# Final MLP of the second GNN layer: output bias moved into the residual, PE/DVE pipeline over node groups re-staggered, start-up step count and unused objects trimmed

A Trainium2 kernel in raw Bass, reviewed for correctness before it was run.

## The reference

~~~python
import numpy as np
import jax
import jax.numpy as jnp
def _softmax(x, axis=-1):
    return jax.nn.softmax(x, axis=axis)
def _gelu(x):
    return jax.nn.gelu(x, approximate=True)
def _silu(x):
    return jax.nn.silu(x)
def _sigmoid(x):
    return jax.nn.sigmoid(x)
def _layernorm(x, axis=-1, eps=1e-05):
    m = jnp.mean(x, axis=axis, keepdims=True)
    v = jnp.var(x, axis=axis, keepdims=True)
    return (x - m) / jnp.sqrt(v + eps)
def _scatter_add(tgt, idx, src, axis=0):
    return tgt.at[idx].add(src)
def _segment_sum(src, seg, n):
    return jax.ops.segment_sum(src, seg, n)
kernel_name = 'mk_gnn_preln_d2_gnn_r8_a18b32'
def setup_inputs(seed: int=0):
    np.random.seed(seed)
    _w = jnp.asarray
    def _rec_inputs():
        import jax
        import jax.numpy as jnp
        _gk = jax.random.key(seed)
        x = -0.0005121 + 1.001 * jax.random.normal(jax.random.fold_in(_gk, 1), (6250, 64), jnp.float32)
        src = jax.random.randint(jax.random.fold_in(_gk, 2), (200000,), 0, 6250, jnp.int32)
        dst = jax.random.randint(jax.random.fold_in(_gk, 3), (200000,), 0, 6250, jnp.int32)
        _o = jnp.argsort(dst, stable=True)
        src = src[_o]
        dst = dst[_o]
        edge_attr_16 = 0.000254156 + 0.999948 * jax.random.normal(jax.random.fold_in(_gk, 11), (200000, 16), jnp.float32)
        return (x, src, dst, edge_attr_16)
    x, src, dst, edge_attr_16 = _rec_inputs()
    def _L0_gnn_setup():
        import jax, jax.numpy as jnp
        import numpy as np
        N = 6250
        E = 100000
        D = 64
        EDGE_DIM = 16
        L = 3
        MSG_IN = 2 * D + EDGE_DIM
        UPD_IN = D + D
        key = jax.random.key(seed)
        ks = jax.random.split(key, 8)
        x = jax.random.normal(ks[0], (N, D), dtype=jnp.float32)
        edge_index = jax.random.randint(ks[1], (2, E), 0, N, dtype=jnp.int64)
        edge_attr = jax.random.normal(ks[2], (E, EDGE_DIM), dtype=jnp.float32)
        sc_m = 1.0 / np.sqrt(MSG_IN)
        sc_u = 1.0 / np.sqrt(UPD_IN)
        msg_w = jax.random.uniform(ks[3], (L, MSG_IN, D), jnp.float32, -sc_m, sc_m)
        msg_b = jax.random.uniform(ks[4], (L, D), jnp.float32, -sc_m, sc_m)
        upd_w = jax.random.uniform(ks[5], (L, UPD_IN, D), jnp.float32, -sc_u, sc_u)
        upd_b = jax.random.uniform(ks[6], (L, D), jnp.float32, -sc_u, sc_u)
        return {'x': x, 'edge_index': edge_index, 'edge_attr': edge_attr, 'msg_w': msg_w, 'msg_b': msg_b, 'upd_w': upd_w, 'upd_b': upd_b}
    _L0_gnn_all = _L0_gnn_setup()
    _L0_gnn_in = {k: v for k, v in _L0_gnn_all.items() if k in ('msg_w', 'msg_b', 'upd_w', 'upd_b')}
    del _L0_gnn_all
    def _L1_gnn_setup():
        import jax, jax.numpy as jnp
        import numpy as np
        EPS = 1e-07
        key = jax.random.key(seed)
        ks = jax.random.split(key, 6)
        N, E, D, H = (6250, 100000, 64, 128)
        x = jax.random.normal(ks[0], (N, D), dtype=jnp.float32)
        edge_index = jax.random.randint(ks[1], (2, E), 0, N, dtype=jnp.int64)
        W1 = jax.random.normal(ks[2], (D, H), dtype=jnp.float32) * (1.0 / np.sqrt(D))
        b1 = jnp.zeros((H,), dtype=jnp.float32)
        W2 = jax.random.normal(ks[3], (H, D), dtype=jnp.float32) * (1.0 / np.sqrt(H))
        b2 = jnp.zeros((D,), dtype=jnp.float32)
        t = jnp.ones((1,), dtype=jnp.float32)
        return {'x': x, 'edge_index': edge_index, 'W1': W1, 'b1': b1, 'W2': W2, 'b2': b2, 't': t}
    _L1_gnn_all = _L1_gnn_setup()
    _L1_gnn_in = {k: v for k, v in _L1_gnn_all.items() if k in ('W1', 'b1', 'W2', 'b2', 't')}
    del _L1_gnn_all
    return {'x': x, 'src': src, 'dst': dst, 'edge_attr_16': edge_attr_16, 'L0_gnn_msg_w': _L0_gnn_in['msg_w'], 'L0_gnn_msg_b': _L0_gnn_in['msg_b'], 'L0_gnn_upd_w': _L0_gnn_in['upd_w'], 'L0_gnn_upd_b': _L0_gnn_in['upd_b'], 'L1_gnn_W1': _L1_gnn_in['W1'], 'L1_gnn_b1': _L1_gnn_in['b1'], 'L1_gnn_W2': _L1_gnn_in['W2'], 'L1_gnn_b2': _L1_gnn_in['b2'], 'L1_gnn_t': _L1_gnn_in['t']}
def reference(x, src, dst, edge_attr_16, L0_gnn_msg_w, L0_gnn_msg_b, L0_gnn_upd_w, L0_gnn_upd_b, L1_gnn_W1, L1_gnn_b1, L1_gnn_W2, L1_gnn_b2, L1_gnn_t):
    import jax
    import jax.numpy as jnp
    def _L0_gnn_ref(x, edge_index, edge_attr, msg_w, msg_b, upd_w, upd_b):
        import jax, jax.numpy as jnp
        import numpy as np
        N = 6250
        E = 100000
        D = 64
        EDGE_DIM = 16
        L = 3
        MSG_IN = 2 * D + EDGE_DIM
        UPD_IN = D + D
        src = edge_index[0]
        dst = edge_index[1]
        n = x.shape[0]
        num_layers = msg_w.shape[0]
        for l in range(num_layers):
            x_i = x[dst]
            x_j = x[src]
            m_in = jnp.concatenate([x_i, x_j, edge_attr], axis=1)
            m = jax.nn.relu(m_in @ msg_w[l] + msg_b[l])
            agg = jax.ops.segment_sum(m, dst, num_segments=n)
            u_in = jnp.concatenate([x, agg], axis=1)
            x = jax.nn.relu(u_in @ upd_w[l] + upd_b[l])
        return x
    def _L1_gnn_ref(x, edge_index, W1, b1, W2, b2, t):
        import jax, jax.numpy as jnp
        import numpy as np
        EPS = 1e-07
        N = x.shape[0]
        src, dst = (edge_index[0], edge_index[1])
        msg = jax.nn.relu(x[src]) + EPS
        logits = msg * t
        seg_max = jax.ops.segment_max(logits, dst, num_segments=N)
        seg_max = jnp.where(jnp.isfinite(seg_max), seg_max, 0.0)
        e = jnp.exp(logits - seg_max[dst])
        denom = jax.ops.segment_sum(e, dst, num_segments=N)
        w = e / denom[dst]
        agg = jax.ops.segment_sum(msg * w, dst, num_segments=N)
        out = agg + x
        h = jax.nn.relu(out @ W1 + b1)
        return h @ W2 + b2
    edge_index = jnp.stack([src, dst])
    h = jnp.maximum(_layernorm(x, axis=-1), 0.0)
    x = x + _L0_gnn_ref(h, edge_index, edge_attr_16, L0_gnn_msg_w, L0_gnn_msg_b, L0_gnn_upd_w, L0_gnn_upd_b)
    h = jnp.maximum(_layernorm(x, axis=-1), 0.0)
    x = x + _L1_gnn_ref(h, edge_index, L1_gnn_W1, L1_gnn_b1, L1_gnn_W2, L1_gnn_b2, L1_gnn_t)
    return x
_drawn_inputs = setup_inputs
def setup_inputs(seed=0):
    import zlib
    import numpy as np
    out = dict(_drawn_inputs(seed))
    spreads = {'L1_gnn_b1': (0.0, 2.0), 'L1_gnn_b2': (0.0, 0.8)}
    factors = {'L0_gnn_upd_b': 3.138}
    for name, (base, spread) in spreads.items():
        noise = np.random.default_rng([zlib.crc32(name.encode()), seed]).standard_normal(out[name].shape)
        drawn = base * np.exp(spread * noise) if base else spread * noise
        out[name] = jnp.asarray(drawn.astype(out[name].dtype))
    for name, factor in factors.items():
        out[name] = (out[name] * factor).astype(out[name].dtype)
    return out
~~~

## The kernel before

This version passed the check below.

Parts that the change does not touch are left out, as marked.

~~~python
from contextlib import ExitStack
import concourse.bass as bass
from concourse import mybir
P = 128
N = 6250
D = 64
ED = 16
E = 200000
LAYERS = 3
H1 = 128
NT = -(-N // P)
NP = NT * P
K = 4
UE = P * K
TURNS = -(-E // (2 * UE * 4))
UNITS = 4 * TURNS
HALF = UNITS * UE
EP = 2 * HALF
ROW = 256
ROWS = EP // ROW
KEEP_W = EP // P
GROUPS = [(c, min(4, NT - c)) for c in range(0, NT, 4)]
NG = len(GROUPS)
START_ROWS = EP + NP
ZW = START_ROWS * D // P // 64
CLEARS = 32
FIRST_COPY = 16
assert FIRST_COPY + NG <= CLEARS and 3 * NG <= NT
EPS_LN = 1e-5
EPS_MSG = 1e-7
FAR = 1.0e38
WEIGHTS_CLEAR = 5
CREDIT = 4
F32 = mybir.dt.float32
I32 = mybir.dt.int32
U8 = mybir.dt.uint8
ALU = mybir.AluOpType
ACT = mybir.ActivationFunctionType
AX = mybir.AxisListType
assert START_ROWS * D == P * 64 * ZW and ZW <= 2 * 2 * K * 2 * D
def done(w):
    return w + 1 + CREDIT
def freed(w, slots):
    return w - slots + 1 + CREDIT
def build(nc, x, src, dst, dst_before, dst_last, attr, msg_w, msg_b, upd_w, upd_b, w1, b1, w2, b2, t, out):
    with ExitStack() as ctx:
        def sb(name, shape, dt=F32):
            return ctx.enter_context(nc.sbuf_tensor(name, shape, dt))
        def ps(name):
            return [ctx.enter_context(nc.psum_tensor(f"{name}{i}", [P, 512], F32)) for i in range(2)]
        def sem(name):
            return ctx.enter_context(nc.semaphore(name))
        table = nc.dram_tensor("table", (NP, D), F32).ap()
        start_rows = nc.dram_tensor("start_rows", (START_ROWS, D), F32).ap()
        sums = nc.dram_tensor("sums", (EP, D), F32).ap()
        numden = nc.dram_tensor("numden", (EP, 2 * D), F32).ap()
        maxima = nc.dram_tensor("maxima", (2 * D, HALF), F32).ap()
        keep_d = nc.dram_tensor("keep_d", (EP,), U8).ap()
        bounds_d = nc.dram_tensor("bounds_d", (NP + 1,), F32).ap()
# ... lines 60 to 62 left out
        ab = big[:, :].rearrange("p (c f) -> p c f", c=NT)
        res = sb("res", [P, NT, D])
        G = sb("G", [P, 4, K, 2, D])
        V = sb("V", [P, 2, K, 2, D])
        At = sb("At", [2 * ED, 2, UE])
        So = sb("So", [P, 2, 2 * K * 2 * D])
        afill = sb("afill", [P, 2, UE])
        pre = sb("pre", [P, 2, UE])
        m = sb("m", [P, 2, UE])
        sT = sb("sT", [P, 2, UE])
        idx = sb("idx", [P, 4, 2 * K], I32)
        wtab = sb("wtab", [D, 3 * D])
        wc = sb("wc", [2 * ED, 2 * D])
        wu = sb("wu", [2 * D, D])
        mb_all = sb("mb_all", [P, 2 * D])
        ub_col = sb("ub_col", [D, 1])
        w1_sb = sb("w1_sb", [D, H1])
        w2_sb = sb("w2_sb", [H1, D])
        b1_col = sb("b1_col", [H1, 1])
        b2_row = sb("b2_row", [1, D])
        t_col = sb("t_col", [P, 1])
        ident = sb("ident", [P, P])
        ones = sb("ones", [1, P])
        def row_wide(tile):
            return tile[:, :, :].rearrange("p r e -> p (r e)")[:, 0:ROWS]
        node_i = sb("node_i", [P, NT], I32)
        node_f = sb("node_f", [P, NT])
        row_f = sb("row_f", [P, NT])
        row_i = sb("row_i", [P, NT], I32)
        upto = sb("upto", [P, NT])
        before = sb("before", [P, NT])
        has = sb("has", [P, NT])
        cross = sb("cross", [P, NT])
        tmp = sb("tmp", [P, NT])
        start_i = sb("start_i", [P, NT], I32)
        end_i = sb("end_i", [P, NT], I32)
        seam_part = sb("seam_part", [P, 3])
        seam_all = sb("seam_all", [P, 3])
        seam_i = sb("seam_i", [P, 3], I32)
        seam_row = sb("seam_row", [P, D])
        seam_sum = sb("seam_sum", [P, D])
# ... lines 104 to 108 left out
        zero_col = sb("zero_col", [1, 1])
        psN, psB, psV, psS = ps("psN"), ps("psB"), ps("psV"), ps("psS")
        HB = NT * D
        def run_max(r, a, b):
# ... lines 113 to 117 left out
        def weighted(r):
            return big[:, r * HB + 2064:r * HB + 2064 + UE]
        psM = psB + psN
        def update_columns(g):
            return V[:, g % 2].rearrange("p k h f -> p (k h f)")
        def table_columns(g):
            return afill[:, g % 2, :]
        def table_bank(g, c):
            return (psS, psV)[c // 2][g % 2]
        def after(i, j):
            return (i, j + 1) if j < 3 else (i + 1, 0)
# ... lines 129 to 136 left out
        ids_ready = sem("ids_ready")
        v_step = sem("v_step")
        rows_found = sem("rows_found")
        row_got = [sem(f"row_got{i}") for i in range(4)]
# ... lines 141 to 155 left out
        upd_weights_in = sem("upd_weights_in")
        mlp_loaded = sem("mlp_loaded")
        tab_turned = sem("tab_turned")
        tab_copied = sem("tab_copied")
# ... lines 160 to 180 left out
        s_stored = [sem(f"s_stored{j}") for j in range(2)]
        reset = sem("reset")
        agg_got = [sem(f"agg_got{g}") for g in range(NG)]
        seam_loaded = sem("seam_loaded")
        seam_spread = sem("seam_spread")
        masked = sem("masked")
        agg_ready = sem("agg_ready")
        upd_turned = sem("upd_turned")
        upd_copied = sem("upd_copied")
        upd_mult = sem("upd_mult")
        x_kept = sem("x_kept")
        identity_copied = sem("identity_copied")
        msg_ready = sem("msg_ready")
        logit_ready = sem("logit_ready")
        pen_ready = sem("pen_ready")
        carry_ready = sem("carry_ready")
        max_ready = sem("max_ready")
        fall_ready = sem("fall_ready")
        ln_step = sem("ln_step")
        diff_ready = sem("diff_ready")
        exp_ready = sem("exp_ready")
        weighted_ready = sem("weighted_ready")
        den_ready = sem("den_ready")
        max_stored = [sem(f"max_stored{j}") for j in range(2)]
        seam_parts_in = sem("seam_parts_in")
        seam_joined = sem("seam_joined")
        seam_patched = sem("seam_patched")
        res_ready = sem("res_ready")
        seam_diff = sem("seam_diff")
        seam_exp = sem("seam_exp")
        fin_turned = sem("fin_turned")
        fin_copied = sem("fin_copied")
        fin_hidden = sem("fin_hidden")
        fin_relu = sem("fin_relu")
        fin_mult = sem("fin_mult")
        fin_done = sem("fin_done")
        out_stored = sem("out_stored")
        first = [s_stored[0], s_stored[1], max_stored[0]] + [s_stored[0], s_stored[1], max_stored[1]]
# ... lines 219 to 233 left out
            return tile.rearrange("c (p k) -> c k p", k=K)[:, k, :]
        def all_cleared(eng):
            for s, value in clear_marks[2:6] + clear_marks[-3:]:
                eng.wait_ge(s, value)
        block = ctx.enter_context(nc.Block())
        @block.sync
        def _(sp):
            def table_weights(l):
                sp.dma_start(wtab[:, 0:D], msg_w[l, 0:D, :]).then_inc(table_weights_in, 16)
                sp.dma_start(wtab[:, D:2 * D], msg_w[l, D:2 * D, :]).then_inc(table_weights_in, 16)
                sp.dma_start(mb_all[:, 0:D], msg_b[bass.ds(l, 1), :].broadcast_to([P, D])).then_inc(table_weights_in, 16)
            sp.dma_start(big[:, 0:KEEP_W].bitcast(I32), dst.rearrange("(p e) -> p e", p=P)).then_inc(dst_loaded, 16)
            sp.dma_start(big[:, 2048:2048 + KEEP_W].bitcast(I32), dst_before.rearrange("(p e) -> p e", p=P)).then_inc(dst_loaded, 16)
            sp.dma_start(row_wide(pre).bitcast(I32), dst_last.partition_broadcast(P)).then_inc(last_loaded, 16)
            sp.dma_start(res[:, :, :], x_v).then_inc(x_loaded, 16)
            sp.dma_start(w1_sb[:, :], w1).then_inc(mlp_loaded, 16)
            sp.dma_start(w2_sb[:, :], w2).then_inc(mlp_loaded, 16)
            sp.dma_start(b1_col[:, :], b1.rearrange("(p a) -> p a", a=1)).then_inc(mlp_loaded, 16)
            sp.dma_start(b2_row[:, :], b2.rearrange("(a n) -> a n", a=1)).then_inc(mlp_loaded, 16)
            sp.dma_start(t_col[:, :], t.partition_broadcast(P)).then_inc(mlp_loaded, 16)
            sp.wait_ge(v_step, WEIGHTS_CLEAR)
            table_weights(0)
            sp.wait_ge(keep_ready, 1)
            sp.dma_start(keep_d.rearrange("(p e) -> p e", p=P), big[:, 4096:4096 + KEEP_W // 4].bitcast(U8)).then_inc(keep_stored, 16)
            sp.wait_ge(keep_stored, 16)
            sp.wait_ge(v_step, 1)
            sp.dma_start(bounds_d[0:1].rearrange("(a b) -> a b", a=1), zero_col[:, :]).then_inc(bounds_stored, 16)
            sp.wait_ge(upto_ready, 1)
            sp.dma_start(bounds_d[1:NP + 1].rearrange("(p c) -> p c", p=P), upto[:, :]).then_inc(bounds_stored, 16)
            sp.wait_ge(bounds_stored, 32)
            sp.dma_start(before[:, :], bounds_d[0:NP].rearrange("(p c) -> p c", p=P)).then_inc(bounds_loaded, 16)
            def load_idx(w, i, j):
                sp.wait_ge(b_ready, freed(w, 4))
                sp.dma_start(idx[:, j, :], src_u[i * 4 + j]).then_inc(idx_ready[j], 16)
            def round_edges(l):
                sp.wait_ge(tab_mult, l * NG + NG)
                sp.dma_start(wc[0:ED, 0:D], msg_w[l, 2 * D:2 * D + ED, :]).then_inc(edge_weights_in, 16)
                sp.dma_start(wc[ED:2 * ED, D:2 * D], msg_w[l, 2 * D:2 * D + ED, :]).then_inc(edge_weights_in, 16)
                sp.dma_start(wu[:, :], upd_w[l, :, :]).then_inc(upd_weights_in, 16)
                sp.dma_start(ub_col[:, :], upd_b[bass.ds(l, 1), :].rearrange("a f -> f a")).then_inc(upd_weights_in, 16)
                for g, (c0, n) in enumerate(GROUPS):
                    sp.wait_ge(ab_ready, l * NG + g + 1)
                    sp.dma_start(table_v[:, c0:c0 + n, :], ab[:, c0:c0 + n, D:2 * D]).then_inc(table_stored, 16)
# ... lines 277 to 290 left out
                for r in range(2):
                    sp.wait_ge(s_stored[r], l * (64 * TURNS) + (64 * TURNS + 32))
                sp.dma_start(seam_sum[:, :], sums[HALF - 1, :].partition_broadcast(P)).then_inc(seam_loaded, 16)
            all_cleared(sp)
            for h in range(2):
                for q in range(4):
                    a, w = q * (HALF // 4), HALF // 4
                    sp.dma_start(keep[D * h:D * h + D, a:a + w],
                                 keep_d[h * HALF + a:h * HALF + a + w].partition_broadcast(D)).then_inc(keep_loaded, 16)
            with sp.Fori(0, LAYERS - 1) as l:
                round_edges(l)
            round_edges(LAYERS - 1)
            for g, (c0, n) in enumerate(GROUPS):
                sp.wait_ge(msg_ready, g + 1)
                sp.dma_start(table_v[:, c0:c0 + n, :], ab[:, c0:c0 + n, 0:D]).then_inc(table_stored, 16)
# ... lines 306 to 308 left out
            W = (LAYERS + 1) * UNITS
# ... lines 310 to 316 left out
            sp.dma_start(seam_max[:, 0, :], maxima[0:D, HALF - 1:HALF].rearrange("f a -> a f"),
                         allow_slow_non_contiguous=True).then_inc(seam_parts_in, 16)
            sp.dma_start(seam_max[:, 1, :], maxima[D:2 * D, bass.ds(column, 1)].rearrange("f a -> a f"),
                         allow_slow_non_contiguous=True).then_inc(seam_parts_in, 16)
            sp.wait_ge(seam_joined, 1)
            sp.dma_start(last_row, seam_part1).then_inc(seam_patched, 16)
            for g, (c, n) in enumerate(GROUPS):
                sp.wait_ge(fin_done, g + 1)
                sp.dma_start(out_v[:, c:c + n, :], res[:, c:c + n, :]).then_inc(out_stored, 16)
            sp.wait_ge(out_stored, 16 * NG)
        @block.gpsimd
        def _(pool):
# ... lines 329 to 387 left out
            W = (LAYERS + 1) * UNITS
# ... lines 389 to 398 left out
        def _(act):
# ... lines 400 to 415 left out
            for q in range(CLEARS):
                if q >= 3:
                    act.wait_ge(*clear_marks[q - 3])
                act.dma_start(clear_v[:, 2 * q:2 * q + 2, :], zeros.broadcast_to([P, 2, ZW])).then_inc(clear_marks[q][0], 16)
                if q == FIRST_COPY - 1:
                    act.wait_ge(var_ready, 1)
# ... lines 422 to 446 left out
            def keep_rows(l, g):
                c0, n = GROUPS[g]
                act.wait_ge(ab_ready, l * NG + (NG + g + 1))
                for a in range(0, n, 2):
                    b = min(2, n - a)
                    ins = nc.scalar.activation(
                        nodes[:, c0 + a:c0 + a + b, 0:D],
                        table_bank(g, a)[:, 0:3 * D * b].rearrange("p (c f) -> p c f", c=b)[:, :, 2 * D:3 * D], ACT.Copy)
                ins.then_inc(x_kept, 1)
            with act.Fori(0, LAYERS - 1) as l:
                round_edges(l)
# ... lines 458 to 465 left out
            for s in range(NG + 2):
# ... lines 467 to 470 left out
                if s >= 2:
                    c0, n = GROUPS[s - 2]
                    act.wait_ge(var_ready, s)
                    nc.scalar.activation(std[:, c0:c0 + n], var[:, c0:c0 + n], ACT.Sqrt).then_inc(std_ready, 1)
            act.wait_ge(mlp_loaded, 80)
            def front(i, j):
                v, r = i * 4 + j, j % 2
# ... lines 478 to 488 left out
            def back(i, j):
# ... lines 490 to 494 left out
                for q, bank in ((0, psS[r]), (1, psV[r])):
                    ins = nc.scalar.activation(rows[:, q], bank[:, :].rearrange("p (k h f) -> p k h f", k=K, h=2), ACT.Copy)
                ins.then_inc(so_ready, 1)
                act.wait_ge(so_ready, done(w))
                for h in range(2):
                    act.dma_start(numden_u[h, v], So[:, r, h * K * 2 * D:(h + 1) * K * 2 * D]).then_inc(s_stored[r], 16)
            def turn(i, first=False, last=False):
                for j in range(4):
                    if not (last and j == 3):
# ... lines 504 to 507 left out
            front(0, 0)
            turn(0, first=True)
            with act.Fori(1, TURNS - 1) as i:
                turn(i)
            turn(TURNS - 1, last=True)
            back(TURNS - 1, 3)
            act.wait_ge(seam_diff, 1)
            nc.scalar.activation(seam_f, seam_max, ACT.Exp).then_inc(seam_exp, 1)
            for g, (c0, n) in enumerate(GROUPS):
                columns(fin_turned, fin_copied, psN, update_columns, 0, g, fin_hidden)
                act.wait_ge(fin_hidden, g + 1)
                if g >= 2:
                    act.wait_ge(fin_mult, g - 1)
                nc.scalar.activation(m[:, g % 2, 0:n * P], psB[g % 2][:, 0:n * P], ACT.Relu, bias=b1_col[:, 0:1])\
                    .then_inc(fin_relu, 1)
        @block.tensor
        def _(pe):
            for s in (v_turned, b_ready, s_turned):
                pe.sem_inc(s, CREDIT)
            pe.wait_ge(consts_ready, 1)
            def turn_nodes(turned, copied, bank, base, g):
                c0, n = GROUPS[g]
                if g >= 2:
                    pe.wait_ge(copied, base + g - 1)
                for c in range(n):
                    ins = pe.transpose(bank[g % 2][:, c * P:(c + 1) * P], nodes[:, c0 + c, :], ident[:, :])
                ins.then_inc(turned, 1)
            def make_table(base, g, last=False):
                pe.wait_ge(tab_copied, base + g + 1)
                if last:
                    if g >= 2:
                        pe.wait_ge(res_ready, g - 1)
                elif g >= 2:
                    pe.wait_ge(ab_ready, base + g - 1)
                    if not isinstance(base, int):
                        pe.wait_ge(x_kept, base + (g - 1 - NG))
                for c in range(GROUPS[g][1]):
                    x_t = table_columns(g)[0:D, c * P:(c + 1) * P]
                    if last:
                        ins = pe.matmul(psS[g % 2][:, c * D:(c + 1) * D], x_t, ident[0:D, 0:D], start=True, stop=True)
                    else:
                        ins = pe.matmul(table_bank(g, c)[:, c % 2 * 3 * D:(c % 2 + 1) * 3 * D], x_t, wtab[:, :],
                                        start=True, stop=True)
                ins.then_inc(tab_mult, 1)
            def update(l, g):
                n = GROUPS[g][1]
                pe.wait_ge(upd_copied, l * NG + g + 1)
                if g >= 2:
                    pe.wait_ge(tab_copied, l * NG + (NG + g - 1))
                pe.matmul(psB[g % 2][0:D, 0:n * P], wu[:, :], update_columns(g)[:, 0:n * P], start=True, stop=True)\
                    .then_inc(upd_mult, 1)
            pe.wait_ge(h_ready, 1)
            pe.wait_ge(v_step, WEIGHTS_CLEAR)
            pe.wait_ge(table_weights_in, 48)
            pe.wait_ge(identity_copied, 1)
            for s in range(NG + 1):
                if s < NG:
                    turn_nodes(tab_turned, tab_copied, psN, 0, s)
                if s >= 1:
                    make_table(0, s - 1)
            def round_edges(l):
                pe.wait_ge(edge_weights_in, l * 32 + 32)
                pe.wait_ge(ab_ready, l * NG + NG)
                pe.sem_inc(pe_turn, 1)
                with pe.Fori(0, TURNS) as i:
                    for j in range(4):
                        w, r = (l * TURNS + i) * 4 + j, j % 2
                        pe.wait_ge(v_ready[r], (w - j) * 16 + 32 * (j // 2) + 32)
                        pe.wait_ge(filled, freed(w, 2))
                        for k in range(K):
                            ins = pe.transpose(by_k(psV[r][:, :], k), V[:, r, k].rearrange("p h f -> p (h f)"), ident[:, :])
                        ins.then_inc(v_turned, 1)
                        pe.wait_ge(attr_ready[r], (w - j) * 8 + 16 * (j // 2) + 16)
                        pe.wait_ge(pre_ready, freed(w, 2))
                        pe.matmul(psB[r][:, :], wc[:, :], At[:, r, :], start=True, stop=False)
                        pe.wait_ge(gathered[j], (w - j) * 32 + 128)
                        for k in range(K):
                            ins = pe.matmul(by_k(psB[r][:, :], k), G[:, j, k].rearrange("p h f -> p (h f)"), ident[:, :],
                                            start=False, stop=(k == K - 1))
                        ins.then_inc(b_ready, 1)
                        pe.wait_ge(s_ready, done(w))
                        pe.wait_ge(so_ready, freed(w, 2))
                        for k in range(K):
                            ins = pe.transpose(psS[r][:, k * P:(k + 1) * P], by_k(sT[:, r, :], k), ident[:, :])
                        ins.then_inc(s_turned, 1)
            with pe.Fori(0, LAYERS - 1) as l:
                round_edges(l)
                for s in range(NG + 2):
                    if s < NG:
                        pe.wait_ge(agg_ready, l * NG + s + 1)
                        turn_nodes(upd_turned, upd_copied, psN, l * NG, s)
                    if s == 1:
                        pe.wait_ge(upd_weights_in, l * 32 + 32)
# ... lines 601 to 609 left out
            for s in range(NG + 2):
                if s < NG:
                    pe.wait_ge(agg_ready, (LAYERS - 1) * NG + s + 1)
                    turn_nodes(upd_turned, upd_copied, psN, (LAYERS - 1) * NG, s)
                if 1 <= s < NG + 1:
                    update(LAYERS - 1, s - 1)
                if s >= 2:
                    make_table(LAYERS * NG, s - 2, last=True)
            pe.wait_ge(res_ready, NG)
            def front(i, j):
# ... lines 620 to 623 left out
                for k in range(K):
                    ins = pe.transpose(by_k(psM[j][:, :], k), G[:, j, k].rearrange("p h f -> p (h f)"), ident[:, :])
                ins.then_inc(b_ready, 1)
            def back(i, j):
                w, r = i * 4 + j + LAYERS * UNITS, j % 2
                pe.wait_ge(s_ready, done(w))
                pe.wait_ge(so_ready, freed(w, 2))
                for tile, bank in ((sT, psS[r]), (afill, psV[r])):
                    for k in range(K):
                        ins = pe.transpose(bank[:, k * P:(k + 1) * P], by_k(tile[:, r, :], k), ident[:, :])
                ins.then_inc(s_turned, 1)
            def turn(i, last=False):
                for j in range(4):
                    if not (last and j >= 2):
                        front(*after(*after(i, j)))
                    back(i, j)
            front(0, 0)
            front(0, 1)
            with pe.Fori(0, TURNS - 1) as i:
                turn(i)
            turn(TURNS - 1, last=True)
            pe.wait_ge(mlp_loaded, 80)
            for g, (c0, n) in enumerate(GROUPS):
                if g == 0:
                    pe.wait_ge(agg_ready, LAYERS * NG + 1)
                    turn_nodes(fin_turned, fin_copied, psN, 0, 0)
                if g + 1 < NG:
                    pe.wait_ge(agg_ready, LAYERS * NG + g + 2)
                    turn_nodes(fin_turned, fin_copied, psN, 0, g + 1)
                pe.wait_ge(fin_copied, g + 1)
                if g >= 2:
                    pe.wait_ge(fin_relu, g - 1)
                pe.matmul(psB[g % 2][:, 0:n * P], w1_sb[:, :], update_columns(g)[0:D, 0:n * P], start=True, stop=True)\
                    .then_inc(fin_hidden, 1)
                pe.wait_ge(fin_relu, g + 1)
                if g >= 2:
                    pe.wait_ge(fin_done, g - 1)
                for c in range(n):
                    o = psV[g % 2][:, c * D:(c + 1) * D]
                    pe.matmul(o, m[:, g % 2, c * P:(c + 1) * P], w2_sb[:, :], start=True, stop=False)
                    ins = pe.matmul(o, ones[0:1, :], b2_row[0:1, :], start=False, stop=True)
                ins.then_inc(fin_mult, 1)
        @block.vector
        def _(dve):
            steps = [0]
            def step(ins):
                steps[0] += 1
                ins.then_inc(v_step, 1)
                dve.wait_ge(v_step, steps[0])
            step(nc.vector.memset(zero_col[:, :], 0.0))
            step(nc.vector.memset(ones[:, :], 1.0))
            step(nc.vector.memset(sT[:, :, :], 1.0))
            step(nc.vector.memset(mb_all[:, :], 0.0))
            step(nc.vector.memset(wc[:, :], 0.0))
            nc.vector.memset(So[:, :, :], 0.0).then_inc(zero_ready, 1)
            for s in (filled, pre_ready, s_ready, carry_ready, max_ready, fall_ready, diff_ready, weighted_ready, den_ready):
                dve.sem_inc(s, CREDIT)
            dve.wait_ge(dst_loaded, 32)
            nc.vector.tensor_tensor(big[:, 4096:4096 + KEEP_W // 4].bitcast(U8), big[:, 0:KEEP_W].bitcast(I32),
                                    big[:, 2048:2048 + KEEP_W].bitcast(I32), ALU.is_equal).then_inc(keep_ready, 1)
            dve.wait_ge(ids_ready, 2)
            step(nc.vector.tensor_copy(node_f[:, :], node_i[:, :]))
            dve.wait_ge(last_loaded, 16)
            for c in range(NT):
                ins = nc.vector.scalar_tensor_tensor(
                    out=row_wide(m), in0=row_wide(pre).bitcast(I32), scalar=node_f[:, c:c + 1], in1=row_wide(sT),
                    op0=ALU.is_le, op1=ALU.mult, accum_out=row_f[:, c:c + 1])
                step(ins)
            step(nc.vector.tensor_scalar(row_f[:, :], row_f[:, :], float(ROWS - 1), None, ALU.min))
            nc.vector.tensor_copy(row_i[:, :], row_f[:, :]).then_inc(rows_found, 1)
            def layer_norm(last):
                def wide(a):
                    return a[:, :].unsqueeze(2).broadcast_to([P, NT, D])
                lo, hi = nodes[:, :, 0:D], nodes[:, :, D:2 * D]
                step(nc.vector.tensor_reduce(mean[:, :], res[:, :, :], AX.X, ALU.add))
                step(nc.vector.tensor_scalar(mean[:, :], mean[:, :], 1.0 / D, None, ALU.mult))
                step(nc.vector.tensor_tensor(lo, res[:, :, :], wide(mean), ALU.subtract))
                step(nc.vector.tensor_tensor(hi, lo, lo, ALU.mult))
                step(nc.vector.tensor_reduce(var[:, :], hi, AX.X, ALU.add))
# ... lines 703 to 711 left out
            def copy_table(base, g):
                c0, n = GROUPS[g]
                dve.wait_ge(tab_mult, base + g + 1)
                for a in range(0, n, 2):
                    b = min(2, n - a)
                    ins = nc.vector.tensor_tensor(ab[:, c0 + a:c0 + a + b, :],
                                                  table_bank(g, a)[:, 0:3 * D * b].rearrange("p (c f) -> p c f", c=b)[:, :, 0:2 * D],
                                                  mb_all[:, :].unsqueeze(1).broadcast_to([P, b, 2 * D]), ALU.add)
                ins.then_inc(ab_ready, 1)
            dve.wait_ge(keep_stored, 16)
            for c in range(NT):
# ... lines 723 to 735 left out
            dve.wait_ge(upto_ready, 1)
            tt, ts = nc.vector.tensor_tensor, nc.vector.tensor_scalar
            step(tt(has[:, :], upto[:, :], before[:, :], ALU.is_gt))
            step(ts(tmp[:, :], upto[:, :], -1.0, 0.0, ALU.add, ALU.max))
# ... lines 740 to 759 left out
            def round_edges(l):
# ... lines 761 to 765 left out
                with dve.Fori(0, TURNS) as i:
                    for j in range(4):
# ... lines 768 to 773 left out
                        dve.wait_ge(b_ready, done(w))
                        nc.vector.tensor_tensor(pre[:, r, :], afill[:, r, :], psB[r][:, :], ALU.add).then_inc(pre_ready, 1)
                        dve.wait_ge(m_ready, done(w))
                        dve.wait_ge(s_turned, freed(w, 2))
# ... lines 778 to 781 left out
                nc.vector.tensor_tensor(ab[:, :, 0:D], tiles(cross, 0, NT),
                                        seam_sum[:, :].unsqueeze(1).broadcast_to([P, NT, D]), ALU.mult).then_inc(seam_spread, 1)
                dve.wait_ge(seam_spread, l + 1)
            def take_sums(l, g):
                c0, n = GROUPS[g]
                agg = nodes[:, c0:c0 + n, D:2 * D]
                dve.wait_ge(agg_got[g], l * (16 * n) + 16 * n)
                tt(agg, agg, tiles(has, c0, n), ALU.mult).then_inc(masked, 1)
                dve.wait_ge(masked, l * NG + g + 1)
                tt(agg, agg, ab[:, c0:c0 + n, 0:D], ALU.add).then_inc(agg_ready, 1)
            with dve.Fori(0, LAYERS - 1) as l:
                round_edges(l)
# ... lines 794 to 800 left out
            def norm_start(g):
# ... lines 802 to 804 left out
                dve.wait_ge(tab_mult, LAYERS * NG + g + 1)
                tt(rg, rg, psS[g % 2][:, 0:n * D].rearrange("p (c f) -> p c f", c=n), ALU.add).then_inc(res_ready, 1)
                dve.wait_ge(res_ready, g + 1)
                step(nc.vector.tensor_reduce(mg, rg, AX.X, ALU.add))
                step(ts(mg, mg, 1.0 / D, None, ALU.mult))
                step(tt(lo, rg, tiles(mean, c0, n), ALU.subtract))
                step(tt(hi, lo, lo, ALU.mult))
                step(nc.vector.tensor_reduce(vg, hi, AX.X, ALU.add))
                ts(vg, vg, 1.0 / D, EPS_LN, ALU.mult, ALU.add).then_inc(var_ready, 1)
            def norm_end(g):
                c0, n = GROUPS[g]
                lo = nodes[:, c0:c0 + n, 0:D]
                dve.wait_ge(std_ready, g + 2)
                step(nc.vector.reciprocal(std[:, c0:c0 + n], std[:, c0:c0 + n]))
                step(tt(lo, lo, tiles(std, c0, n), ALU.mult))
                ts(ab[:, c0:c0 + n, 0:D], lo, 0.0, EPS_MSG, ALU.max, ALU.add).then_inc(msg_ready, 1)
                dve.wait_ge(msg_ready, g + 1)
# ... lines 822 to 834 left out
            def front(i, j):
# ... lines 836 to 843 left out
                dve.wait_ge(max_ready, done(v))
                tt(expo(r)[:, 0:UE], run_max(r, 0, UE), run_max(r, 1, UE + 1), ALU.subtract).then_inc(fall_ready, 1)
                tt(expo(r)[:, UE:2 * UE], logit(r), run_max(r, 1, UE + 1), ALU.subtract)
                dve.wait_ge(fall_ready, done(v))
                tt(expo(r)[:, 0:UE], expo(r)[:, 0:UE], pre[:, r, :], ALU.add).then_inc(diff_ready, 1)
            def back(i, j):
                v, r = i * 4 + j, j % 2
                w = v + LAYERS * UNITS
                dve.wait_ge(exp_ready, done(v))
                tt(weighted(r), expo(r)[:, UE:2 * UE], psM[j][:, :], ALU.mult).then_inc(weighted_ready, 1)
                dve.wait_ge(s_turned, freed(w, 2))
                nc.vector.tensor_tensor_scan(afill[:, r, :], expo(r)[:, 0:UE], expo(r)[:, UE:2 * UE],
                                             afill[:, 1 - r, UE - 1:UE], ALU.mult, ALU.add).then_inc(den_ready, 1)
                dve.wait_ge(weighted_ready, done(v))
                nc.vector.tensor_tensor_scan(sT[:, r, :], expo(r)[:, 0:UE], weighted(r),
                                             sT[:, 1 - r, UE - 1:UE], ALU.mult, ALU.add).then_inc(s_ready, 1)
                dve.wait_ge(den_ready, done(v))
                dve.wait_ge(s_ready, done(w))
            def turn(i, last=False):
                for j in range(4):
                    if not (last and j == 3):
                        front(*after(i, j))
                    back(i, j)
            front(0, 0)
            with dve.Fori(0, TURNS - 1) as i:
                turn(i)
            turn(TURNS - 1, last=True)
            dve.wait_ge(seam_parts_in, 64)
            flag = seam_all[0:1, 2:3]
            top = pre[0:1, 0, 0:D].unsqueeze(1)
            step(tt(top, seam_max[:, 0:1, :], seam_max[:, 1:2, :], ALU.max))
            tt(seam_max, seam_max, top.broadcast_to([1, 2, D]), ALU.subtract).then_inc(seam_diff, 1)
            dve.wait_ge(seam_exp, 1)
            step(ts(seam_f[:, 1, :], seam_f[:, 1, :], -1.0, flag, ALU.add, ALU.mult))
            step(ts(seam_f[:, 1, :], seam_f[:, 1, :], 1.0, None, ALU.add))
            step(ts(seam_f[:, 0, :], seam_f[:, 0, :], flag, None, ALU.mult))
            step(tt(seam_part0, seam_part0, seam_f[:, 0:1, :].broadcast_to([1, 2, D]), ALU.mult))
            step(tt(seam_part1, seam_part1, seam_f[:, 1:2, :].broadcast_to([1, 2, D]), ALU.mult))
            tt(seam_part1, seam_part1, seam_part0, ALU.add).then_inc(seam_joined, 1)
            for g, (c0, n) in enumerate(GROUPS):
                dve.wait_ge(agg_got[g], LAYERS * 16 * n + 16 * n)
                num, den = ab[:, c0:c0 + n, 0:D], ab[:, c0:c0 + n, D:2 * D]
                step(nc.vector.reciprocal(den, den))
                step(tt(num, num, den, ALU.mult))
                step(tt(num, num, tiles(has, c0, n), ALU.mult))
                tt(nodes[:, c0:c0 + n, 0:D], nodes[:, c0:c0 + n, 0:D], num, ALU.add).then_inc(agg_ready, 1)
                if g >= 2:
                    dve.wait_ge(fin_mult, g - 1)
                    tt(res[:, c0 - 8:c0 - 4, :], res[:, c0 - 8:c0 - 4, :],
                       psV[g % 2][:, 0:4 * D].rearrange("p (c f) -> p c f", c=4), ALU.add).then_inc(fin_done, 1)
            for g in range(NG - 2, NG):
                c0, n = GROUPS[g]
                dve.wait_ge(fin_mult, g + 1)
                tt(res[:, c0:c0 + n, :], res[:, c0:c0 + n, :],
                   psV[g % 2][:, 0:n * D].rearrange("p (c f) -> p c f", c=n), ALU.add).then_inc(fin_done, 1)
def kernel(**inputs):
    import numpy as np
    import concourse.bacc as bacc
    from concourse.bass_utils import run_bass_kernel_spmd
    src = np.zeros((EP,), np.int32)
    src[:E] = inputs["src"]
    src = np.ascontiguousarray(src.reshape(2, UNITS, P, K).transpose(1, 2, 3, 0)).reshape(-1)
    dst = np.full((EP,), N, np.int32)
    dst[:E] = inputs["dst"]
    attr = np.zeros((EP, ED), np.float32)
    attr[:E] = inputs["edge_attr_16"]
    attr = np.ascontiguousarray(attr.reshape(2, HALF, ED).transpose(0, 2, 1)).reshape(2 * ED, HALF)
    x = np.zeros((NP, D), np.float32)
    x[:N] = inputs["x"]
    arrays = {
# ... lines 914 to 916 left out
        "w1": inputs["L1_gnn_W1"], "b1": inputs["L1_gnn_b1"], "w2": inputs["L1_gnn_W2"],
        "b2": inputs["L1_gnn_b2"], "t": inputs["L1_gnn_t"],
    }
    arrays = {k: np.ascontiguousarray(a) for k, a in arrays.items()}
    nc = bacc.Bacc("TRN2", target_bir_lowering=False, num_devices=1)
    args = [nc.dram_tensor(k, a.shape, mybir.dt.from_np(a.dtype), kind="ExternalInput").ap() for k, a in arrays.items()]
    out = nc.dram_tensor("out", (NP, D), F32, kind="ExternalOutput").ap()
# ... lines 924 to 927 left out
~~~

## The change

The change removes the rank-one bias matmul (`ones` times `b2_row`) from the last MLP. `b2` is loaded as a broadcast tile, `b2_all`, and added once to `res` on the vector engine before the seam work. The tensor engine's final loop becomes a three-stage pipeline over node groups (transpose group s, first product of s-1, second product of s-2), so that the PE does not wait for each group's Relu. The vector engine collects results three groups late to match. The `ones` memset, one PE wait and the `ln_step` semaphore go away, and `WEIGHTS_CLEAR` falls to 4.

~~~diff
--- before.py
+++ after.py
@@ -28,9 +28,9 @@
 assert FIRST_COPY + NG <= CLEARS and 3 * NG <= NT
 EPS_LN = 1e-5
 EPS_MSG = 1e-7
 FAR = 1.0e38
-WEIGHTS_CLEAR = 5
+WEIGHTS_CLEAR = 4
 CREDIT = 4
 F32 = mybir.dt.float32
 I32 = mybir.dt.int32
 U8 = mybir.dt.uint8
@@ -78,12 +78,11 @@
         ub_col = sb("ub_col", [D, 1])
         w1_sb = sb("w1_sb", [D, H1])
         w2_sb = sb("w2_sb", [H1, D])
         b1_col = sb("b1_col", [H1, 1])
-        b2_row = sb("b2_row", [1, D])
+        b2_all = sb("b2_all", [P, D])
         t_col = sb("t_col", [P, 1])
         ident = sb("ident", [P, P])
-        ones = sb("ones", [1, P])
         def row_wide(tile):
             return tile[:, :, :].rearrange("p r e -> p (r e)")[:, 0:ROWS]
         node_i = sb("node_i", [P, NT], I32)
         node_f = sb("node_f", [P, NT])
@@ -195,9 +194,8 @@
         pen_ready = sem("pen_ready")
         carry_ready = sem("carry_ready")
         max_ready = sem("max_ready")
         fall_ready = sem("fall_ready")
-        ln_step = sem("ln_step")
         diff_ready = sem("diff_ready")
         exp_ready = sem("exp_ready")
         weighted_ready = sem("weighted_ready")
         den_ready = sem("den_ready")
@@ -248,9 +246,9 @@
             sp.dma_start(res[:, :, :], x_v).then_inc(x_loaded, 16)
             sp.dma_start(w1_sb[:, :], w1).then_inc(mlp_loaded, 16)
             sp.dma_start(w2_sb[:, :], w2).then_inc(mlp_loaded, 16)
             sp.dma_start(b1_col[:, :], b1.rearrange("(p a) -> p a", a=1)).then_inc(mlp_loaded, 16)
-            sp.dma_start(b2_row[:, :], b2.rearrange("(a n) -> a n", a=1)).then_inc(mlp_loaded, 16)
+            sp.dma_start(b2_all[:, :], b2.partition_broadcast(P)).then_inc(mlp_loaded, 16)
             sp.dma_start(t_col[:, :], t.partition_broadcast(P)).then_inc(mlp_loaded, 16)
             sp.wait_ge(v_step, WEIGHTS_CLEAR)
             table_weights(0)
             sp.wait_ge(keep_ready, 1)
@@ -556,9 +554,8 @@
                     pe.wait_ge(tab_copied, l * NG + (NG + g - 1))
                 pe.matmul(psB[g % 2][0:D, 0:n * P], wu[:, :], update_columns(g)[:, 0:n * P], start=True, stop=True)\
                     .then_inc(upd_mult, 1)
             pe.wait_ge(h_ready, 1)
-            pe.wait_ge(v_step, WEIGHTS_CLEAR)
             pe.wait_ge(table_weights_in, 48)
             pe.wait_ge(identity_copied, 1)
             for s in range(NG + 1):
                 if s < NG:
@@ -642,37 +639,37 @@
             with pe.Fori(0, TURNS - 1) as i:
                 turn(i)
             turn(TURNS - 1, last=True)
             pe.wait_ge(mlp_loaded, 80)
-            for g, (c0, n) in enumerate(GROUPS):
-                if g == 0:
-                    pe.wait_ge(agg_ready, LAYERS * NG + 1)
-                    turn_nodes(fin_turned, fin_copied, psN, 0, 0)
-                if g + 1 < NG:
-                    pe.wait_ge(agg_ready, LAYERS * NG + g + 2)
-                    turn_nodes(fin_turned, fin_copied, psN, 0, g + 1)
-                pe.wait_ge(fin_copied, g + 1)
-                if g >= 2:
-                    pe.wait_ge(fin_relu, g - 1)
-                pe.matmul(psB[g % 2][:, 0:n * P], w1_sb[:, :], update_columns(g)[0:D, 0:n * P], start=True, stop=True)\
-                    .then_inc(fin_hidden, 1)
+            def last_product(g):
                 pe.wait_ge(fin_relu, g + 1)
                 if g >= 2:
                     pe.wait_ge(fin_done, g - 1)
-                for c in range(n):
-                    o = psV[g % 2][:, c * D:(c + 1) * D]
-                    pe.matmul(o, m[:, g % 2, c * P:(c + 1) * P], w2_sb[:, :], start=True, stop=False)
-                    ins = pe.matmul(o, ones[0:1, :], b2_row[0:1, :], start=False, stop=True)
+                for c in range(GROUPS[g][1]):
+                    ins = pe.matmul(psV[g % 2][:, c * D:(c + 1) * D], m[:, g % 2, c * P:(c + 1) * P], w2_sb[:, :],
+                                    start=True, stop=True)
                 ins.then_inc(fin_mult, 1)
+            for s in range(NG + 2):
+                if s < NG:
+                    pe.wait_ge(agg_ready, LAYERS * NG + s + 1)
+                    turn_nodes(fin_turned, fin_copied, psN, 0, s)
+                if 1 <= s < NG + 1:
+                    g, n = s - 1, GROUPS[s - 1][1]
+                    pe.wait_ge(fin_copied, g + 1)
+                    if g >= 2:
+                        pe.wait_ge(fin_relu, g - 1)
+                    pe.matmul(psB[g % 2][:, 0:n * P], w1_sb[:, :], update_columns(g)[0:D, 0:n * P], start=True, stop=True)\
+                        .then_inc(fin_hidden, 1)
+                if s >= 2:
+                    last_product(s - 2)
         @block.vector
         def _(dve):
             steps = [0]
             def step(ins):
                 steps[0] += 1
                 ins.then_inc(v_step, 1)
                 dve.wait_ge(v_step, steps[0])
             step(nc.vector.memset(zero_col[:, :], 0.0))
-            step(nc.vector.memset(ones[:, :], 1.0))
             step(nc.vector.memset(sT[:, :, :], 1.0))
             step(nc.vector.memset(mb_all[:, :], 0.0))
             step(nc.vector.memset(wc[:, :], 0.0))
             nc.vector.memset(So[:, :, :], 0.0).then_inc(zero_ready, 1)
@@ -867,8 +864,10 @@
             front(0, 0)
             with dve.Fori(0, TURNS - 1) as i:
                 turn(i)
             turn(TURNS - 1, last=True)
+            dve.wait_ge(mlp_loaded, 80)
+            step(tt(res[:, :, :], res[:, :, :], b2_all[:, :].unsqueeze(1).broadcast_to([P, NT, D]), ALU.add))
             dve.wait_ge(seam_parts_in, 64)
             flag = seam_all[0:1, 2:3]
             top = pre[0:1, 0, 0:D].unsqueeze(1)
             step(tt(top, seam_max[:, 0:1, :], seam_max[:, 1:2, :], ALU.max))
@@ -886,13 +885,13 @@
                 step(nc.vector.reciprocal(den, den))
                 step(tt(num, num, den, ALU.mult))
                 step(tt(num, num, tiles(has, c0, n), ALU.mult))
                 tt(nodes[:, c0:c0 + n, 0:D], nodes[:, c0:c0 + n, 0:D], num, ALU.add).then_inc(agg_ready, 1)
-                if g >= 2:
-                    dve.wait_ge(fin_mult, g - 1)
-                    tt(res[:, c0 - 8:c0 - 4, :], res[:, c0 - 8:c0 - 4, :],
-                       psV[g % 2][:, 0:4 * D].rearrange("p (c f) -> p c f", c=4), ALU.add).then_inc(fin_done, 1)
-            for g in range(NG - 2, NG):
+                if g >= 3:
+                    dve.wait_ge(fin_mult, g - 2)
+                    tt(res[:, c0 - 12:c0 - 8, :], res[:, c0 - 12:c0 - 8, :],
+                       psV[(g - 3) % 2][:, 0:4 * D].rearrange("p (c f) -> p c f", c=4), ALU.add).then_inc(fin_done, 1)
+            for g in range(NG - 3, NG):
                 c0, n = GROUPS[g]
                 dve.wait_ge(fin_mult, g + 1)
                 tt(res[:, c0:c0 + n, :], res[:, c0:c0 + n, :],
                    psV[g % 2][:, 0:n * D].rearrange("p (c f) -> p c f", c=n), ALU.add).then_inc(fin_done, 1)
~~~

## The check

The check is the build for the chip, then a run in the instruction-level simulator with its race detector on. The run must end, and the outputs must be finite and agree with the reference within bounds. The ways it can end:

A. it passes
B. a data race: two accesses to the same memory (SBUF, PSUM or DRAM) that nothing orders, a PSUM bank conflict among them
C. a semaphore race: a wait that different increments can meet, or an increment or clear that is not ordered with a wait and can change what the wait sees
D. deadlock or hang: instructions wait on each other for ever, whether the build finds the cycle, the simulator stops, or the run times out
E. NaN or inf turns up in an output or on the way
F. wrong values: finite, but they differ from the reference by more than the check allows
G. a read of memory that was never written or still holds another tile's data, or an access out of bounds
H. the build refuses the kernel: no space, an operand or instruction that the hardware rules do not allow, or a check of the builder such as low-precision accumulation
I. the chip stops the program with an error

## The review, before the run

**Deadlock in the final pipeline (highest risk).** NT = 49, so NG = 13; the last group has one tile.
- PE trip s does turn(s), hidden(s-1), then `last_product(s-2)`.
- `last_product(g)` runs at s = g+2 and needs `fin_done >= g-1`. That increment comes in DVE trip g+1, which waits `fin_mult >= g-1`, met by `last_product(g-2)` at PE s = g.
- At s = g+2 the PE also needs DVE trip g+2's `agg_ready`. That lies behind DVE trip g+1, so again only behind PE s = g. Every edge points to an earlier trip.
- ACT's Relu(g) needs hidden(g) at s = g+1 and `fin_mult >= g-1` from s = g. `last_product(g)` needs Relu(g) one trip later.
- Tail: `last_product(11)` at s = 13 needs `fin_done >= 10`, given in DVE trip 12 after `fin_mult >= 10` (s = 11). `last_product(12)` needs 11, given by the tail's g = 10 after `fin_mult >= 11` (s = 12). No cycle.

A lag of two on the DVE would have closed a cycle with this PE order: DVE trip g would wait for `last_product(g-2)` at s = g, still fine for agg(g) but with no slack. Three is comfortable.

**Counts.** DVE trips 3..12 finish groups 0..9 and `range(NG - 3, NG)` finishes 10..12, so 13 `fin_done` arrive in group order. SP waits up to 13. The slice `c0 - 12:c0 - 8` is group g-3, always four tiles wide.

**Banks and buffers.**
- psV: the PE rewrites bank g%2 only after `fin_done >= g-1`, when group g-2 has been read. The DVE reads `psV[(g - 3) % 2]`, the right parity.
- psB: hidden(g) waits `fin_relu >= g-1`. Safe.
- psN: `turn_nodes` waits `copied >= g-1`. Safe.
- `m`: ACT waits `fin_mult >= g-1` before rewriting the half. Safe.
- `V` columns pass `fin_hidden` to `columns` as the release; that call is unchanged.
- Entry from the attention phase still passes through `agg_ready >= LAYERS * NG + 1`.
- The product matmuls become single `start=True, stop=True` writes on disjoint columns. Nothing accumulates, so clearing the bank's written bits does no harm.

**`res` plus `b2_all`.** `res` is last written in `norm_start`, and DVE waits `res_ready` after each write. Its visible readers there, the row sum and the subtraction of `mean`, are waited steps. The new add is a `step` too, so later adds see it. SP stores only after `fin_done`. The bias enters once, after the norm has consumed `res`, so the result is res + b2 + h@W2 as in the reference. Five DMAs still raise `mlp_loaded` to 80, and DVE now waits for all of them. `b2.partition_broadcast(P)` gives [128, 64], and the unsqueeze and broadcast to [P, NT, D] has the same form as `seam_sum`.

**Start-up steps.** The steps are now `zero_col` 1, `sT` 2, `mb_all` 3, `wc` 4, so `WEIGHTS_CLEAR = 4` still covers `mb_all` and `wc` before SP loads weights. `sp.wait_ge(v_step, 1)` still means `zero_col`. The removed PE wait is implied: `table_weights_in` counts DMAs that SP issues after its own `v_step` wait. Before reading `wc` the PE also waits `ab_ready`, which DVE raises after its waited memsets.

**Space and build.** `b2_all` reserves the same bytes per partition as `b2_row` did, and `ones` frees 512. One semaphore fewer is used.

**Least trust.** Hidden lines could still name `ln_step` or `ones`, or alias `res`. The visible norm code uses `step`, and `ln_step` is missing from the credited semaphores. The only visible readers of `ones` were the removed matmuls. A hidden fixed wait on `v_step` would now wait one step later, which is the safe direction for data.

Chances: A 91%, B 2%, C 1%, D 2%, E 0.5%, F 1.5%, G 0.5%, H 1%, I 0.5%.
Forecast: A

## The result

The version passed the check.

## Why

**Final pipeline, no cycle.** NT = 49 gives 13 groups.
- In PE trip s come `turn_nodes` for group s, the first product of s-1, then `last_product(s - 2)`.
- DVE trip g raises `agg_ready` for group g, and only then reaches `dve.wait_ge(fin_mult, g - 2)`. That wait is met by `last_product(g-3)` in PE trip g-1, which needs no later `agg_ready` than group g-1's.
- In the other direction, `pe.wait_ge(fin_done, g - 1)` stands in PE trip g+2. It needs group g-2 collected, which happens in DVE trip g+1, behind PE trip g.
- ACT's Relu of group g needs the first product in PE trip g+1 and `fin_mult >= g-1` from PE trip g. Its consumer stands in PE trip g+2.

The tail holds too. `last_product(11)` in trip 13 needs ten `fin_done`, the tenth given in DVE trip 12. `last_product(12)` in trip 14 needs eleven, the eleventh given by the first trip of `for g in range(NG - 3, NG):`.

A lag of one would hang. DVE trip g would then wait for `last_product(g-1)`, which stands in PE trip g+1. That trip begins by waiting for `agg_ready` of group g+1, raised only in DVE trip g+1, behind the blocked wait. This is worked from the code; not run.

**Count and parity.** DVE trips 3 to 12 collect groups 0 to 9, and the tail collects 10 to 12. SP's `sp.wait_ge(fin_done, g + 1)` therefore reaches 13. Had the tail kept `range(NG - 2, NG)`, only twelve increments would come and SP would wait for ever.

The bank index is `psV[(g - 3) % 2]`. Under an odd lag the old `psV[g % 2]` would name the other bank, giving values that are not this group's, with nothing ordering the read against the PE's next write there. Neither slip was run.

**psV reuse.** A bank is rewritten only after `fin_done >= g-1`, so after DVE has read group g-2 from it. The first two writes follow `fin_relu`, and ACT reaches Relu only after its attention copies out of psV. Each output is now one matmul with `start=True, stop=True`, so no partial sum depends on the bank's written bits.

**`res` and the bias.** The last write of `res` shown before the new add is followed by `dve.wait_ge(res_ready, g + 1)`. The readers shown, the row sum and the subtraction of `mean`, are waited steps. The new add is a `step` after `dve.wait_ge(mlp_loaded, 80)`, and five DMAs of 16 make 80. The layer norm has taken its input by then, so the bias does not leak into it.

On paper the result differs from the old sum only in the order of the additions; the bias also no longer passes through the PE. The inputs give `L1_gnn_b2` a spread of 0.8, so a bias lost or added twice would be an error of about that size, which the check can be expected to show, though its bounds are not printed.

**Start-up.** With the `ones` memset gone, `mb_all` is step 3 and `wc` step 4. `WEIGHTS_CLEAR = 4` makes SP wait for both. A value of 2 would have let the `mb_all` load run beside its memset. The dropped PE wait is implied by `pe.wait_ge(table_weights_in, 48)`, since SP issues those loads after its own wait.

**Not settled.** The pass reports no times, so the gain is unmeasured. The body of `columns` and any further uses of `v_step` lie in lines left out; for these the pass itself is the evidence.

## On a chip

No run on a chip is shown. Two points that matter on a chip are covered in the code shown: the VectorE skill page says same-engine order alone does not make a read after a write safe, and the new `res` add is a waited `step`; the DMA skill page says only the full count on a shared semaphore means the data landed, and every visible wait on `mlp_loaded` asks for 80. Speed on the chip remains open.

## The review in hindsight

The forecast was right. The deciding step was the trip-by-trip walk, "Every edge points to an earlier trip", carried through the tail with real numbers for groups 11 and 12. The parity check of `psV[(g - 3) % 2]` and the count of 13 `fin_done` closed the other likely faults.

One sentence is wrong: "A lag of two on the DVE would have closed a cycle with this PE order". It contradicts itself by ending "still fine for agg(g) but with no slack". With a lag of two, DVE trip g raises `agg_ready` for group g first and then waits for `last_product(g-2)` in PE trip g, which needs no later `agg_ready`. That is no cycle, only a wait on the same trip. A lag of one does close a cycle. The slip did not touch the forecast.

The review showed that the bias enters once but did not note that the drawn `b2` is nonzero, which is what makes the check able to see it.

## What to carry to other kernels

When a loop split over engines is re-staggered, write down for each wait the producer's trip and the consumer's trip, and confirm that these edges, together with each engine's own order, close no cycle, tail included. Change the lag, the tail range, the slice offset and the bank parity together: with two banks, an odd change of lag flips the bank. When a numbered step is removed, recount every fixed wait on that counter. When a term moves from a PSUM accumulation to an in-place add, check that every earlier reader of the buffer has finished and that the test inputs make the term nonzero.
